# A change to a kernel

A Trainium2 kernel in raw Bass. Each change is traced through the code before it is run; then its result is given, and at the end why.

## The inputs

From the reference program:

~~~python
kernel_name = 'mk_macaron_d2_jaxref_r8_895da4'
~~~

The reference program's inputs, by name, type and shape:

~~~text
L0_attn_x: float32 [8, 256, 128]
L0_attn_qkv_w: float32 [384, 128]
L0_attn_qkv_b: float32 [384]
L0_attn_out_w: float32 [128, 128]
L0_attn_out_b: float32 [128]
L0_attn_decay_alpha: float32 [16]
L0_ffn_wqkv: float32 [2, 128, 1536]
L0_ffn_q_scale: float32 [2, 64]
L0_ffn_k_scale: float32 [2, 64]
L0_ffn_wo: float32 [2, 512, 128]
L0_ffn_ln_g: float32 [2, 128]
L0_ffn_ln_b: float32 [2, 128]
L0_ffn_w1: float32 [2, 128, 682]
L0_ffn_b1: float32 [2, 682]
L0_ffn_w2: float32 [2, 341, 128]
L0_ffn_b2: float32 [2, 128]
L1_attn_w_qkv: float32 [128, 384]
L1_attn_b_qkv: float32 [384]
L1_attn_w_gate: float32 [128, 128]
L1_attn_b_gate: float32 [128]
L1_attn_w_proj: float32 [128, 128]
L1_attn_b_proj: float32 [128]
L1_attn_ln_g: float32 [128]
L1_attn_ln_b: float32 [128]
L1_ffn_Ws1: float32 [128, 512]
L1_ffn_bs1: float32 [512]
L1_ffn_Ws2: float32 [256, 128]
L1_ffn_bs2: float32 [128]
L1_ffn_We1: float32 [12, 128, 768]
L1_ffn_be1: float32 [12, 768]
L1_ffn_We2: float32 [12, 384, 128]
L1_ffn_be2: float32 [12, 128]
L1_ffn_Wr: float32 [128, 12]
L1_ffn_br: float32 [12]
~~~

## The kernel

This version passes the check below. Parts that the changes do not touch are left out, as marked.

~~~python
from collections import namedtuple
from contextlib import ExitStack
import concourse.bass as bass
import itertools
import numpy as np
from concourse import mybir
F32 = mybir.dt.float32
U32 = mybir.dt.uint32
F16 = mybir.dt.float16
BF16 = mybir.dt.bfloat16
ALU = mybir.AluOpType
ACT = mybir.ActivationFunctionType
AX_X = mybir.AxisListType.X
P = 128
D = 128
NBATCH, SEQ = 8, 256
NT = NBATCH * SEQ // P
CH = 512
NCH = NT * P // CH
CT = CH // P
DEPTH, LH, LD, WIN = 2, 8, 64, 64
INNER = LH * LD
HID = int(D * 4 * 2 / 3)
HCH = [(0, 128), (128, 128), (256, HID - 256)]
QK_SCALE = 8.0
AH, AD, ABLK = 16, 8, 32
E, HS, HR, TAU = 12, 2 * D, 3 * D, 1.5
NEG = -1e25
LN_EPS, DEN_EPS = 1e-5, 1e-6
ARENA = 25002
NXT = (2 * NT * P) // P + E
NU = (2 * NT * P - P) // P + E
def quarter(q):
    return (NU - q + 3) // 4
V_BE1, V_BS1, V_B1, V_LG, V_LB, V_QKVB, V_LQKVB, V_LGATE, V_LNG, V_LNB, V_N = (
    0, 72, 76, 88, 90, 92, 95, 98, 99, 100, 101)
SEMS = """
inv_b stored inv_ps st_y2 st_y3 ld_x zeroed wt_ready ld_first ld_pe ld_late ld_w vec_ps ph_pe ph_act ph_dve
ph_pool x_new stats_raw stats_ready p_self rs_ready ln_done ln_ps q_ps k_ps v_ps vx1 sqk_done rq_ab rk_ab
qr_ready kadd_ready vx0 ssk_raw ss_ready rn_ready kr_ready qT_ps qT_ready kT_ps kT_ready v_ready sim_ready
mx_ready smax_ready exp_done rden_ready probs_ready pT_ps pT_ready pv_done o_ready y_ps x1_done m_stats m_raw
# ... lines 42 to 48 stand in the diff
Semaphores = namedtuple("Semaphores", SEMS)
def rotary_tables():
    f = np.float32
    half = np.arange(0, LD, 2, dtype=f)
    inv = f(1.0) / np.power(f(10000.0), half / f(LD)).astype(f)
    t = np.arange(SEQ, dtype=f)
    fr = (t[:, None] * inv[None, :]).astype(f)
    fr = np.concatenate([fr, fr], -1)
    base = ((half + f(0.4 * LD)) / f(1.4 * LD)).astype(f)
    power = ((t - SEQ // 2) / f(WIN // 2)).astype(f)
    sc = np.power(base[None, :].astype(f), power[:, None]).astype(f)
    sc = np.concatenate([sc, sc], -1)
    sign = np.concatenate([-np.ones(LD // 2, f), np.ones(LD // 2, f)])
    cos, sin = np.cos(fr).astype(f), np.sin(fr).astype(f) * sign
    tabs = np.stack([QK_SCALE * cos * sc, QK_SCALE * sin * sc, cos / sc, sin / sc]).astype(f)
    return np.ascontiguousarray(tabs.reshape(4, 2, P, LD).transpose(2, 0, 1, 3))
def constants():
    i, j = np.arange(P)[:, None], np.arange(P)[None, :]
    f = np.float32
    band0 = np.where((j <= i) & (i - j <= WIN), 0, NEG).astype(f)
    key1 = np.where(i < WIN, np.where(j < WIN, P + j, j), P + j)
    band1 = np.where((key1 <= i + P) & (i + P - key1 <= WIN), 0, NEG).astype(f)
    part = np.arange(P)
    g, r1, u = part // 32, part // 8 % 4, part % 8
    acon = np.zeros((P, 12 + 4 * AH), f)
    atab = np.zeros((P, 2, 4, SEQ), f)
    pos = np.arange(SEQ)
    blk, loc = pos // ABLK, pos % ABLK - ABLK // 2
    for r in range(4):
        acon[:, r] = r1 == r
        acon[:, 4 + r] = r1 == (r + 1) % 4
        acon[:, 8 + r] = r1 == (r + 2) % 4
        acon[part, 12 + r * AH + 4 * g + r] = 1
        for b in range(SEQ // ABLK):
            side = np.sign(blk - b)
            atab[(r1 == (r + 1) % 4) & (u == b), 0, r] = -(ABLK * abs(blk - b) + side * loc) * (side != 0)
            atab[(r1 == (r + 1) % 4) & (u == b), 1, r] = blk == b
            atab[(r1 == (r + 2) % 4) & (u == b), 0, r] = blk == b
            atab[(r1 == (r + 2) % 4) & (u == b), 1, r] = np.sign(b - blk) * loc
        atab[(r1 == (r + 3) % 4) & (u == 0), 1, r] = -1
    tri = (i <= j).astype(f)
# ... lines 90 to 104 left out
def build(nc, a, out):
    with ExitStack() as ctx:
# ... lines 107 to 123 left out
        vec = sb("vec", [P, V_N])
        mhalf = sb("mhalf", [P, NT])
        ebase = sb("ebase", [P, NT])
        qs_row = sb("qs_row", [P, DEPTH, LD])
        ks_row = sb("ks_row", [P, DEPTH, LD])
        b2_row = sb("b2_row", [P, DEPTH, D])
# ... lines 130 to 146 left out
        arena = sb("arena", [P, ARENA])
        def cut(start, *shape):
            n = int(np.prod(shape))
            assert start + n <= ARENA
            v = arena[:, start:start + n]
            names = "abcd"[:len(shape)]
            if len(shape) > 1:
                sizes = dict(zip(names[1:], shape[1:]))
                v = v.rearrange(f"p ({' '.join(names)}) -> p {' '.join(names)}", **sizes)
            return v
        wqkv = cut(18432, DEPTH, 3 * INNER)
        wo = cut(21504, DEPTH, 4, D)
        w1 = cut(22528, 2 * HID)
        w2 = cut(23210, DEPTH, 3, D)
        rtab = cut(23978, DEPTH, 4, 2, LD)
# ... lines 162 to 166 left out
        kT = [cut(n * 1024, 4, SEQ) for n in range(2)]
        qT = [cut(2048 + n * 1024, 4, SEQ) for n in range(2)]
        vv = [cut(4096 + n * 1024, 2, INNER) for n in range(2)]
        vx = [cut(6144 + n * 512, INNER) for n in range(2)]
        rab = cut(7168, 4, INNER)
        sq = cut(9216, 2, INNER)
        qr = cut(10240, INNER)
        kadd = cut(10752, INNER)
        kr = cut(11264, INNER)
# ... lines 176 to 181 left out
        sm = [sb(f"sm{n}", [P, 2, SEQ]) for n in range(2)]
# ... lines 183 to 193 left out
        gl = sb("gl", [P, 3, CH])
        act_b = sb("act_b", [P, 3, CH])
# ... lines 196 to 198 left out
        vs = cut(0, NT, AH, 32)
        qTa, kTa = cut(8192, NT * P), cut(10240, NT * P)
        qs, ks = cut(12288, 2, 4, SEQ), cut(14336, 2, 4, SEQ)
        atab = cut(16384, 2, 4, SEQ)
        apick = sb("apick", [P, 4, AH])
        acoef = sb("acoef", [P, 3, 4])
        aon = [x1b[:, :], xs[:, :]]
        aoT = [hn[:, :], hT2[:, :]]
        def flat(t):
            return t[:, :, :].rearrange("p a b -> p (a b)")
        gl_flat, act_flat = flat(gl), flat(act_b)
        mpad = act_flat[:, 0:1024].rearrange("p (r t c) -> p r t c", r=4, t=2)
        oraw = [v[:, 1024:1312].rearrange("p (r t g d) -> p r t g d", r=4, t=2, g=4)
                for v in (gl_flat, act_flat)]
        oT_flat = flat(oT)
        aos = [oT_flat[:, n * SEQ:(n + 1) * SEQ] for n in range(2)]
        arec = ss[:, :, :].rearrange("p a (b g) -> p (a b) g", g=4).rearrange("p (r t) g -> p r t g", t=2)
        def alphaD(h):
            return gl_flat[:, h * ABLK:(h + 1) * ABLK]
        def aP(n, g):
            k = 4 * (n % 2) + g
            return flat((sm[0], sm[1], pA[0], pA[1], pB[0], pB[1])[k]) if k < 6 else pT[k - 6][:, :]
        def halves(t):
            return [t[:, n * NT * E:(n + 1) * NT * E].rearrange("p (t e) -> p t e", e=E) for n in range(2)]
        oh = halves(flat(pA[0]))
        both, lg = halves(flat(pA[1]))
        tot, pre0 = halves(flat(pB[0]))
        pre1, place = halves(flat(pB[1]))
        prod, wtmp = halves(pT[0])
        need = pT[1][:, 0:E * NT].rearrange("p (e t) -> p e t", e=E)
        top = sb("top", [P, NT, 8])
        idx = sb("idx", [P, NT, 8], U32)
        idf = sb("idf", [P, NT, 2])
        rw = sb("rw", [P, NT, 4])
        wc = sb("wc", [P, 2, NT])
        wT = sb("wT", [P, CH])
        iota16 = sb("iota16", [P, NXT + P], F16)
        ntile = sb("ntile", [P, E])
        etile = sb("etile", [P, 2, E])
        ecmp = sb("ecmp", [P, NXT, E])
        tef = sb("tef", [P, 2, NXT])
        te = sb("te", [P, NXT], U32)
        posf = sb("posf", [P, 2, NT])
        pos = sb("pos", [P, 2, 2, NT], U32)
        posh = sb("posh", [P, 2, 2, NT])
        code = sb("code_sb", [P, 2, NT])
# ... lines 245 to 258 stand in the diff
        z0, z1 = flat(pB[0]), flat(pB[1])
        z2, noT = pT[0][:, :], pT[1][:, :]
        osb = sm[0][:, :, :].rearrange("p a (b d) -> p (a b) d", d=P)
        vA = [cut(E * 5 * HR, CT, D + 1), act_flat[:, 0:CT * (D + 1)].rearrange("p (t d) -> p t d", d=D + 1)]
        am = [flat(sm[1])[:, 0:384], cut(E * 5 * HR + 516, 384)]
        ndr = sb("ndr", [P, 2, CT])
        u_rows = nc.dram_tensor("u_rows", [NT * P, D], F32, kind="Internal").ap()
        y_rows = nc.dram_tensor("y_rows", [2 * NT * P + NXT * P, D], F32, kind="Internal").ap()
        block = ctx.enter_context(nc.Block())
        engines = ("pe", "act", "dve", "pool")
        done = {"pe": s.ph_pe, "act": s.ph_act, "dve": s.ph_dve, "pool": s.ph_pool}
        def phase_end(eng, me, k):
            eng.drain().then_inc(done[me], 1)
            for other in engines:
                if other != me:
                    eng.wait_ge(done[other], k)
            eng.sem_inc(s.passed, 1)
        def wait_apart(eng, sem, count):
            eng.wait_ge(sem, count)
            eng.sem_inc(s.passed, 1)
        def bc(ap, shape):
            return ap.broadcast_to(shape)
        def heads(ap):
            return ap.rearrange("p (h d) -> p h d", h=LH)
        def flipped(ap):
            return ap.rearrange("p (h a d) -> p h a d", h=LH, a=2)[:, :, ::-1, :]
        N_ZEROED = 3
        N_FIRST, N_PE, N_VEC, N_LATE = 4, 2, 26, 31
        def setup_sync(sp):
            def row(ap, n):
                return ap.rearrange("(o n) -> o n", o=1).broadcast_to([P, n])
            x_rows = a["L0_attn_x"].rearrange("b (t p) d -> p (b t) d", p=P)
            def x_chunk(c, sem):
                ts = slice(c * CT, (c + 1) * CT)
                sp.dma_start(X[:, ts, :], x_rows[:, ts, :]).then_inc(sem, 16)
            qkv = a["L0_ffn_wqkv"].rearrange("l k n -> k l n")
            x_chunk(0, s.ld_x)
            sp.dma_start(ident[:, :], a["ident"]).then_inc(s.ld_pe, 16)
            sp.dma_start(wqkv[:, 0, :], qkv[:, 0, :]).then_inc(s.ld_pe, 16)
            for c in range(1, NCH):
                x_chunk(c, s.ld_xr)
            first = [(rot[:, :, :, :], a["rot"])]
            for t, src in ((ks_row, a["L0_ffn_k_scale"]), (qs_row, a["L0_ffn_q_scale"])):
                first.append((t[:, :, :], src.rearrange("(o l) d -> o l d", o=1).broadcast_to([P, DEPTH, LD])))
# ... lines 303 to 309 left out
            vec_loads = [(vec_rows[V_BE1:V_BE1 + 72, :], a["L1_ffn_be1"].rearrange("e (c k) -> (e c) k", k=P)),
                         (vec_rows[V_BS1:V_BS1 + 4, :], a["L1_ffn_bs1"].rearrange("(c k) -> c k", k=P)),
# ... lines 312 to 317 left out
            for l in range(DEPTH):
# ... lines 319 to 330 left out
            late = [(b2_row[:, :, :], a["L0_ffn_b2"].rearrange("(o l) d -> o l d", o=1).broadcast_to([P, DEPTH, D])),
# ... lines 332 to 363 left out
        TABLES = {"k0": 1, "q0": 2, "casts": 3, "vec": 4, "l1": 5, "aw": 6}
# ... lines 365 to 380 left out
        def vec_out(dve):
            dve.wait_ge(s.vec_ps, 1)
            dve.tensor_copy(vec[:, :], BO[:, 0:V_N]).then_inc(s.wt_ready, 1)
            dve.wait_ge(s.wt_ready, TABLES["vec"])
            dve.tensor_scalar(vec[:, V_QKVB:V_QKVB + 1], vec[:, V_QKVB:V_QKVB + 1], AD ** -0.5, None, ALU.mult)
# ... lines 386 to 420 left out
        def xe_out(act, n, c, bank):
            w = NT * P // XE[n]
            act.wait_ge(s.ln_ps, XE_N[n] + c + 1)
            turned_out(act, uT[:, c * w:(c + 1) * w], bank[:, 0:w], True).then_inc(s.uT_ready, 1)
# ... lines 425 to 444 left out
        def lo_pe(pe, l, pb):
# ... lines 446 to 517 left out
            def pv(q):
# ... lines 519 to 524 left out
                if not n:
                    pe.wait_ge(s.wt_ready, TABLES["vec"])
                if n == 2 * NT:
                    pe.wait_ge(s.uT_ready, NCH + NBATCH)
# ... lines 529 to 642 left out
        def lo_act(act, l, pb):
# ... lines 644 to 670 left out
            def exps(q, x):
# ... lines 672 to 677 left out
                for u in range(4):
                    m = act.activation(pr[:, u * P:(u + 1) * P], BS[x][:, u * P:(u + 1) * P], ACT.Exp,
                                       bias=nb8[:, par, x, u:u + 1], scale=rn[:, q % 4, 0, 2 * u + x:2 * u + x + 1],
# ... lines 681 to 754 left out
        H = cut(14336, NT, D)
# ... lines 756 to 759 left out
        def ff_pe(pe, l, pb):
# ... lines 761 to 770 left out
            def up(b):
                pe.wait_ge(s.hT2_ready, hb + b + 1)
                for c, (h0, n) in enumerate(HCH):
                    if b:
                        pe.wait_ge(s.act_ready, 3 * (hb + b - 1) + c + 1)
                    elif c == 0:
                        pe.wait_ge(s.exp_done, 2 * (pb + 1) * NT)
                        pe.wait_ge(s.ld_w, 16 * (pb + 1))
# ... lines 779 to 826 left out
        def ff_dve(dve, l, pb, coef):
# ... lines 828 to 850 left out
            def act(b, c):
# ... lines 852 to 856 left out
                dve.scalar_tensor_tensor(act_of(b, c, n), MG[c][0:n, 0:SEQ], vec[0:n, r:r + 1], gl_of(b, c, n),
# ... lines 858 to 894 left out
        def ff_act(act, l, pb):
            hb = pb * NBATCH
            def gelu(b):
                for c, (h0, n) in enumerate(HCH):
                    act.wait_ge(s.up_ps, 3 * (hb + b) + c + 1)
                    r = l * 6 + V_B1 + 3 + c
                    act.activation(gl_of(b, c, n), MG[c][0:n, SEQ:2 * SEQ], ACT.Gelu, bias=vec[0:n, r:r + 1])\
                        .then_inc(s.gelu_done, 1)
            def h_out(b):
                act.wait_ge(s.hnT_ps, hb + b + 1)
                act.activation(hT2[:, :], MT[:, 0:SEQ], ACT.Identity, bias=vec[:, l + V_LB:l + V_LB + 1],
                               scale=vec[:, l + V_LG:l + V_LG + 1]).then_inc(s.hT2_ready, 1)
# ... lines 907 to 917 left out
        def ff_pool(pool, l, pb):
# ... lines 919 to 927 left out
            def bias(b):
# ... lines 929 to 934 left out
            def step(j):
                if 0 <= j + 2 < NBATCH:
                    h_power(j + 2)
                if 0 <= j < NBATCH:
                    bias(j)
# ... lines 940 to 942 left out
        def site_pe(pe, site, ph):
            lo0, ff0 = lo_pe(pe, 0, 2 * site), ff_pe(pe, 0, 2 * site)
            lo1, ff1 = lo_pe(pe, 1, 2 * site + 1), ff_pe(pe, 1, 2 * site + 1)
            if not site:
                pe.wait_ge(s.ld_pe, 16 * N_PE)
                xe_turned(pe, 0, 0, BO)
                pe.wait_ge(s.uT_ready, 1)
# ... lines 950 to 956 left out
                pe.wait_ge(s.uT_ready, 2)
# ... lines 958 to 960 left out
                pe.wait_ge(s.uT_ready, NCH)
# ... lines 962 to 1090 left out
        def site_act(act, site, ph):
# ... lines 1092 to 1155 left out
            if not site:
                act.wait_ge(s.alpha_ready, 2)
                act.activation(alpha_w[:, 2, :], alpha_w[:, 1, :], ACT.Ln, bias=1.0).then_inc(s.alpha_ready, 1)
# ... lines 1159 to 1196 left out
        def site_sync(sp, site):
            for l in range(DEPTH):
                pb = l + site * DEPTH
                if pb:
                    sp.wait_ge(s.up_ps, 3 * NBATCH * pb)
                sp.dma_start(w1[:, :], a["L0_ffn_w1"][l, :, :]).then_inc(s.ld_w, 16)
# ... lines 1203 to 1227 left out
        def ap_pe(pe, ph):
# ... lines 1229 to 1233 left out
            for c in range(NCH):
# ... lines 1235 to 1238 left out
                for k, bank in enumerate((bq, bk)):
                    m = pe.matmul(bank[:, :], awT[:, k, :], uT[:, c * CH:(c + 1) * CH], start=True, stop=True)
# ... lines 1241 to 1247 left out
        def ap_act(act, ph):
            act.preload_act_table(ACT.Exp)
            for c in range(NCH):
                cs = slice(c * CH, (c + 1) * CH)
                act.wait_ge(s.aq_ps, c + 1)
                act.activation(qTa[:, cs], B[4 * (c % 2)][:, :], ACT.Identity, bias=vec[:, V_QKVB:V_QKVB + 1],
                               scale=AD ** -0.5)
                act.activation(kTa[:, cs], B[4 * (c % 2) + 1][:, :], ACT.Identity,
                               bias=vec[:, V_QKVB + 1:V_QKVB + 2]).then_inc(s.aq_ready, 1)
            phase_end(act, "act", ph)
        def ap_dve(dve, ph):
# ... lines 1259 to 1262 left out
            dve.tensor_tensor(gl_flat[:, 0:AH * ABLK].rearrange("p (h d) -> p h d", h=AH),
# ... lines 1264 to 1299 left out
        def aa_pe(pe):
            def diagonal(banks, r, sem):
                for x in range(4):
                    for g in range(4):
                        m = pe.matmul(bass.AP(tensor=banks[g], offset=32 * x * 512 + 32 * x,
# ... lines 1305 to 1309 left out
            def sim(n):
# ... lines 1311 to 1322 left out
                if r == 1 and b > 2:
                    pe.wait_ge(s.uT_ready, NCH + b - 2)
# ... lines 1325 to 1476 left out
                if b > 1:
                    act.wait_ge(s.a_yps, b - 1)
                act.activation(aoT[b % 2], AS[2][:, 0:SEQ], ACT.Copy).then_inc(s.a_oTs, 1)
            def step(n):
                if n < NA:
                    exps(n, 0)
                if 0 <= n - 1 < NA:
                    pv_out(n - 1)
                if 0 <= n - 2 < NA:
                    o_out(n - 2)
                if n % 4 == 2 and n > 4:
                    o_turned_out(n // 4 - 1)
                if n % 4 == 3 and n > 8:
                    xe_out(act, 1, n // 4 - 2, AS[2])
                if n < NA:
                    exps(n, 1)
            return Aa(step)
        def strips(pool, b):
            cols = slice(b * SEQ, (b + 1) * SEQ)
            mask = bc(acon[:, 0:4].unsqueeze(2), [P, 4, SEQ])
            for k, (dst, src) in enumerate(((qs, qTa), (ks, kTa))):
                strip = dst[:, b % 2, :, :]
                pool.tensor_tensor(strip, bc(src[:, cols].unsqueeze(1), [P, 4, SEQ]), mask, ALU.mult)\
                    .then_inc(s.a_strip, 1)
                pool.wait_ge(s.a_strip, 4 * b + 2 * k + 1)
                pool.tensor_tensor(strip, strip, atab[:, k, :, :], ALU.add).then_inc(s.a_strip, 1)
        def ap_pool(pool, ph):
            pool.wait_ge(s.alpha_ready, 8)
            pool.wait_ge(s.aq_ready, 1)
            strips(pool, 0)
            phase_end(pool, "pool", ph)
        def aa_pool(pool):
            assert COEF[2] == 1.0
            pool.tensor_tensor(X[:, :, :], X[:, :, :], bc(ob_row[:, :].unsqueeze(1), [P, NT, D]), ALU.add)
            for b in range(1, NBATCH + 2):
                if b < NBATCH:
                    if b > 1:
                        pool.wait_ge(s.a_simT, SIMS * 4 * (b - 1))
                    strips(pool, b)
                if b > 2:
# ... lines 1517 to 1528 stand in the diff
        def sh_up(g):
            return B[1 + 2 * g], B[2 + 2 * g]
        XIN, XY, SH_OUT = B[0], (B[6], B[7]), B[5]
        XG_BANK, XA_BANK = (B[2], B[4]), (B[1], B[3])
        W_BANK = B[7]
        XGELU = [gl_flat[:, n * HR:(n + 1) * HR] for n in range(2)]
        XACT = [act_flat[:, n * HR:(n + 1) * HR] for n in range(4)]
        SH_AT = {2: 0, 5: 1}
        SH_ACT_AT = {5: 2, 8: 3}
        SH_LAST = (2, 3)
        OCT = 2
        LAG = 12
        OH_POOL = (3, 6)
        def oh_pool(m):
            return sum(1 for k in range(m) if k % 8 in OH_POOL)
        def r_pools(k0):
            return k0 * (2 + oh_pool(2 * NT))
        def oh_dve(m):
            return m - oh_pool(m)
        LD_X = (s.ld_x0, s.ld_x1, s.ld_x2, s.ld_x3, s.ld_x4, s.ld_x5, s.ld_x6, s.ld_x7)
        def x_loads(k0, buf):
            return k0 * (NU // XG + (buf < NU % XG))
        def expert(eng, n):
            return eng.value_load(te[0:1, n:n + 1], min_val=0, max_val=E - 1)
        def mx_pe(pe, k0):
            kc, base = k0 * NCH, k0 * NU
            def up(c, g):
                if c:
                    pe.wait_ge(s.s_a, 2 * (kc + c - 1) + g + 1)
                for half in range(2):
                    m = pe.matmul(sh_up(g)[half][:, :], ws1[:, (2 * half + g) * P:(2 * half + g + 1) * P],
                                  uT[:, c * CH:(c + 1) * CH], start=True, stop=True)
                m.then_inc(s.s_up, 1)
            def shared(c):
                pe.wait_ge(s.s_act, 2 * (kc + c) + 2)
                if c:
                    pe.wait_ge(s.s_tmp, kc + c)
                for j in range(CT):
                    js = slice(j * P, (j + 1) * P)
                    for k in range(2):
                        pe.matmul(SH_OUT[:, js], acts[:, c, k, js], ws2[:, k, :], start=(j == 0 and k == 0), stop=False,
                                  skip_group_check=True)
                if not c:
                    pe.wait_ge(s.r_wT, k0 + 1)
                pe.matmul(SH_OUT[:, :], wT[:, c * P:(c + 1) * P], be2[:, :, :].rearrange("p t d -> p (t d)"),
                          start=False, stop=True, skip_group_check=True).then_inc(s.s_dn, 1)
            def weights_turn():
                pe.wait_ge(s.r_w, k0 + 1)
                for c in range(NCH):
                    m = pe.transpose(W_BANK[:, c * P:(c + 1) * P],
                                     wts[:, c * CT:(c + 1) * CT, :].rearrange("p t e -> p (t e)"), ident[:, :])
                m.then_inc(s.r_wps, 1)
            def counts():
                pe.wait_ge(s.r_both, k0 + 1)
                flat_both = both.rearrange("p t e -> p (t e)")
                pe.matmul(RING_CUM[:, 0:NT * E], strict[:, :], flat_both, start=True, stop=True)
                pe.matmul(RING_CUM[:, 256:256 + NT * E], ones[:, :], flat_both, start=True, stop=True)\
                    .then_inc(s.r_cum, 1)
            def ring(m):
                pe.wait_ge(s.inv_b, k0 * oh_dve(2 * NT) + oh_dve(m + 1))
                if oh_pool(m + 1):
                    pe.wait_ge(s.r_pool, r_pools(k0) + 2 + oh_pool(m + 1))
                pe.matmul(RING_INV, ringA[:, m, :], ringB[:, m, :],
                          start=(m == 0), stop=(m == 2 * NT - 1)).then_inc(s.inv_ps, 1)
            def expert(n):
                return pe.value_load(te[0:1, bass.ds(n, 1)], min_val=0, max_val=E - 1)
            def x_turn(i, o, q):
                n, buf = 8 * i + 4 * o + q, 4 * o + q
                pe.wait_ge(LD_X[buf], 16 * (x_loads(k0, buf) + i + 1))
                if not (isinstance(i, int) and n == 0):
                    pe.wait_ge(s.x_T, base + n)
# ... lines 1600 to 1606 stand in the diff
                else:
                    pe.wait_ge(s.x_act, 3 * (base + n - 1))
                for half, bank in ((1, XG_BANK), (0, XA_BANK)):
                    for j in range(3):
                        m = pe.matmul(bank[q % 2][:, j * P:(j + 1) * P],
                                      we1[q][:, half * HR + j * P:half * HR + (j + 1) * P], xT[:, q, :],
                                      start=True, stop=True)
                    m.then_inc(s.x_up, 1)
            def x_down(i, o, q):
                n = 8 * i + 4 * o + q
                e = expert(n)
                pe.wait_ge(s.x_act, 3 * (base + n + 1))
                if isinstance(i, int) and n == 1:
                    pe.wait_ge(s.r_wT, k0 + 1)
                elif not (isinstance(i, int) and n == 0):
                    pe.wait_ge(s.x_y, base + n - 1)
                for j in range(3):
                    m = pe.matmul(XY[q % 2][:, 0:D], XACT[q][:, j * P:(j + 1) * P],
                                  we2[:, bass.ds(e * HR + j * D, D)], start=(j == 0), stop=(j == 2))
                m.then_inc(s.x_dn, 1)
            def group(i, o):
                for q in range(4):
                    n = 8 * i + 4 * o + q
                    if not (isinstance(i, int) and n >= NU):
                        x_up(i, o, q)
                    if q > 1:
                        x_down(i, o, q - 2)
                    elif o:
                        x_down(i, 0, q + 2)
                    elif not (isinstance(i, int) and i == 0):
                        x_down(i - 1, 1, q + 2)
                    if not (isinstance(i, int) and n + 2 >= NU):
                        k = 4 * o + q + 2
                        x_turn(i + k // 8, k % 8 // 4, k % 4)
                    if isinstance(i, int) and n in SH_AT:
                        shared(SH_AT[n])
            up(0, 0)
            up(0, 1)
            counts()
            for c in range(1, NCH):
                up(c, 0)
# ... lines 1648 to 1654 stand in the diff
            x_turn(0, 0, 1)
            weights_turn()
            for i in range(OCT):
                group(i, 0)
                group(i, 1)
            with pe.Fori(OCT, NU // 8) as i:
                group(i, 0)
                group(i, 1)
            group(NU // 8, 0)
            x_down(NU // 8, 0, 2)
            for c in SH_LAST:
                shared(c)
        def mx_act(act, k0):
            kc, base = k0 * NCH, k0 * NU
# ... lines 1669 to 1675 stand in the diff
                if n > 3:
                    act.wait_ge(s.x_up, 2 * (base + n - 3))
                act.activation(xT[:, n % 4, :], XIN[:, 0:P], ACT.Copy).then_inc(s.x_T, 1)
            def gelu(n, e):
                if n > 1:
                    act.wait_ge(s.x_act, 3 * (base + n - 1))
                act.wait_ge(s.x_up, 2 * (base + n) + 1)
                for j in range(3):
                    js = slice(j * P, (j + 1) * P)
                    act.activation(XGELU[n % 2][:, js], XG_BANK[n % 2][:, js], ACT.Gelu,
                                   bias=vec[:, bass.ds(e * 6 + (3 + j), 1)]).then_inc(s.x_gl, 1)
            def y_out(n):
                act.wait_ge(s.x_dn, base + n + 1)
                if n + k0 * NU > 3:
                    act.wait_ge((s.st_y0, s.st_y1, s.st_y2, s.st_y3)[n % 4], 16 * (quarter(n % 4) * k0 + n // 4))
                act.activation(yb[:, n % 4, :], XY[n % 2][:, 0:D], ACT.Copy).then_inc(s.x_y, 1)
            act.preload_act_table(ACT.Gelu)
            for c in range(NCH):
                for g in range(2):
                    hidden(c, g)
            act.wait_ge(s.r_pool, r_pools(k0) + 2)
            x_out(0)
            x_out(1)
            act.wait_ge(s.r_wps, k0 + 1)
            act.activation(wT[:, :], W_BANK[:, :], ACT.Copy).then_inc(s.r_wT, 1)
            for n in range(NU + 2):
                if n < NU:
                    gelu(n, expert(act, n))
                if n > 1:
                    y_out(n - 2)
                if n + 2 < NU:
                    x_out(n + 2)
        R_PLACES = 29
        R_STEPS = 43
        R_TILES = 22
        def mx_dve(dve, k0, coef):
            kc, base = k0 * NCH, k0 * NU
            taken = [k0 * R_STEPS]
            def done_(m):
                m.then_inc(s.r_self, 1)
# ... lines 1716 to 1732 left out
            def softmax():
                dve.wait_ge(s.r_pool, r_pools(k0) + 1)
# ... lines 1735 to 1743 left out
                dve.tensor_tensor(wts[:, :, 0:E], wts[:, :, 0:E], wtmp, ALU.add).then_inc(s.r_w, 1)
# ... lines 1745 to 1801 left out
            for m in range(2 * NT):
                n, t = m // NT, m % NT
                if t % 8 == 0:
                    dve.tensor_tensor(ringB[:, m:m + 8, :], bc(iota16[:, 0:NXT].unsqueeze(1), [P, 8, NXT]),
                                      bc(posh[:, 0, n, t:t + 8].unsqueeze(2), [P, 8, NXT]), ALU.is_equal)
                if m % 8 in OH_POOL:
                    continue
                dve.tensor_scalar(ringA[:, m, :], iota16[:, NXT:NXT + P], posh[:, 1, n, t:t + 1], code[:, n, t:t + 1],
                                  ALU.is_equal, ALU.mult).then_inc(s.inv_b, 1)
            dve.wait_ge(s.inv_ps, (k0 + 1) * 2 * NT)
            done_(dve.tensor_copy(inv[:, 0, :], RING_INV))
            own()
            done_(dve.scalar_tensor_tensor(inv[:, 1, :], inv[:, 0, :], -1.0, inv[:, 0, :], ALU.mult, ALU.max))
            done_(dve.tensor_scalar(inv[:, 2, :], inv[:, 0, :], 0.0, None, ALU.is_equal))
            done_(dve.tensor_scalar(inv[:, 4, :], inv[:, 0, :], 0.0, float(NT * P), ALU.is_lt, ALU.mult))
            own()
            done_(dve.tensor_scalar(inv[:, 3, :], inv[:, 1, :], -1.0, 0.0, ALU.add, ALU.max))
            own()
            dve.tensor_copy(inv_u[:, 0, :], inv[:, 3, :]).then_inc(s.r_tab, 1)
            softmax()
            done_(dve.tensor_tensor(inv[:, 2, :], inv[:, 2, :], slot[:, :], ALU.mult))
            done_(dve.tensor_tensor(inv[:, 4, :], inv[:, 4, :], inv[:, 3, :], ALU.add))
            own()
            done_(dve.tensor_tensor(inv[:, 4, :], inv[:, 4, :], inv[:, 2, :], ALU.add))
            own()
            dve.tensor_copy(inv_u[:, 1, :], inv[:, 4, :]).then_inc(s.r_tab, 1)
            for n in range(2):
                m = dve.tensor_scalar(wc[:, n, :], rw[:, :, 2 + n], coef, None, ALU.mult)
            done_(m)
            own()
            assert taken[0] == (k0 + 1) * R_STEPS, taken
            def act_in(n, e):
                if n > 3:
                    dve.wait_ge(s.x_dn, base + n - 3)
                dve.wait_ge(s.x_up, 2 * (base + n) + 2)
                for j in range(3):
                    js = slice(j * P, (j + 1) * P)
                    dve.wait_ge(s.x_gl, 3 * (base + n) + j + 1)
                    dve.scalar_tensor_tensor(XACT[n % 4][:, js], XA_BANK[n % 2][:, js], vec[:, bass.ds(e * 6 + j, 1)],
                                             XGELU[n % 2][:, js], ALU.add, ALU.mult).then_inc(s.x_act, 1)
# ... lines 1842 to 1858 stand in the diff
                    shared_act(SH_ACT_AT[n])
            for c in SH_LAST:
                shared_in(c)
        BACK = ((0, 1, 2, 3), (0, 1, 2, 3))
        def sums(k0, c):
            return 2 * NT + c * (CT + 1) if k0 else 2 * c * CT
        def wait_added(eng, k0, c):
            eng.wait_ge(s.x_sum, sums(k0, c) + (CT + 1 if k0 else 2 * CT))
        def gathered(n, c):
            return (U[:, :, :], uT[:, :].rearrange("p (t d) -> p t d", d=D))[n][:, c * CT:(c + 1) * CT, :]
        def add_experts(dve, k0, c):
            dve.wait_ge((s.gat0, s.gat1, s.gat2, s.gat3)[c], 16 * 2 * (k0 + 1))
            dve.wait_ge(s.s_tmp, NCH * (k0 + 1))
            for n in range(2):
                for t in range(c * CT, (c + 1) * CT):
                    if n:
                        dve.wait_ge(s.x_sum, sums(k0, c) + t - c * CT + 1)
                    dve.scalar_tensor_tensor(X[:, t, :], gathered(n, c)[:, t - c * CT, :], wc[:, n, t:t + 1], X[:, t, :],
                                             ALU.mult, ALU.add).then_inc(s.x_sum, 1)
        def scale_second(act, c):
            act.wait_ge((s.gat0, s.gat1, s.gat2, s.gat3)[c], 16 * 4)
            for t in range(CT):
                g = gathered(1, c)[:, t, :]
                m = act.activation(g, g, ACT.Identity, scale=wc[:, 1, c * CT + t:c * CT + t + 1])
            m.then_inc(s.x_scaled, 1)
        def add_last(dve, c):
            xc = X[:, c * CT:(c + 1) * CT, :]
            dve.wait_ge((s.gat0, s.gat1, s.gat2, s.gat3)[c], 16 * 4)
            dve.wait_ge(s.s_tmp, NCH * 2)
            for t in range(CT):
                dve.scalar_tensor_tensor(xc[:, t, :], gathered(0, c)[:, t, :], wc[:, 0, c * CT + t:c * CT + t + 1],
                                         xc[:, t, :], ALU.mult, ALU.add).then_inc(s.x_sum, 1)
            dve.wait_ge(s.x_scaled, c + 1)
            dve.wait_ge(s.x_sum, sums(1, c) + CT)
            dve.tensor_tensor(xc, xc, gathered(1, c), ALU.add).then_inc(s.x_sum, 1)
        def mx_pool(pool, k0):
            kc, base = k0 * NCH, k0 * NU
            def gather(n):
                if n >= XG:
                    pool.wait_ge(s.x_ps, base + n - XG + 1)
                pool.indirect_dma_start(xg[:, n % XG, :], None, u_rows[:, :],
                                        bass.IndirectOffsetOnAxis(ap=inv_u[:, 0, n:n + 1], axis=0))\
                    .then_inc(LD_X[n % XG], 16)
            def scatter(n):
                pool.wait_ge(s.x_y, base + n + 1)
                pool.indirect_dma_start(y_rows[:, :], bass.IndirectOffsetOnAxis(ap=inv_u[:, 1, n:n + 1], axis=0),
                                        yb[:, n % 4, :], None)\
                    .then_inc((s.st_y0, s.st_y1, s.st_y2, s.st_y3)[n % 4], 16)
            pool.wait_ge(s.r_m12, k0 + 1)
            pool.tensor_tensor(rw[:, :, 1], ebase[:, :], rw[:, :, 0], ALU.pow).then_inc(s.r_pool, 1)
            pool.wait_ge(s.r_self, k0 * R_STEPS + R_TILES)
            pool.tensor_scalar(tef[:, 1, :], tef[:, 0, :], float(E - 1), 0.0, ALU.min, ALU.add).then_inc(s.p_self, 1)
            pool.wait_ge(s.p_self, next(p_own))
            pool.tensor_copy(te[:, :], tef[:, 1, :]).then_inc(s.r_pool, 1)
            pool.wait_ge(s.r_self, k0 * R_STEPS + R_PLACES)
            for m in range(2 * NT):
                if m % 8 in OH_POOL:
                    n, t = m // NT, m % NT
                    pool.tensor_scalar(ringA[:, m, :], iota16[:, NXT:NXT + P], posh[:, 1, n, t:t + 1],
                                       code[:, n, t:t + 1], ALU.is_equal, ALU.mult).then_inc(s.r_pool, 1)
            pool.wait_ge(s.r_tab, 2 * k0 + 1)
            pool.wait_ge(s.stored, 16 * (k0 + 1))
            for n in range(NU + LAG):
                if n < NU:
                    gather(n)
                if n == LAG:
                    pool.wait_ge(s.r_tab, 2 * k0 + 2)
                if n >= LAG:
                    scatter(n - LAG)
        N_EW = 3
        def mx_sync(sp, k0):
            base = k0 * NU
            if not k0:
                sp.wait_ge(s.x1_done, 4 * NT)
                sp.wait_ge(s.ld_w, 16 * 2 * DEPTH)
                for n in range(N_EW):
# ... lines 1935 to 1949 stand in the diff
                for n in range(2):
                    dst = (U[:, :, :], uT[:, :].rearrange("p (t d) -> p t d", d=D))[n][:, c * CT:(c + 1) * CT, :]
                    r0 = (n * NT + c * CT) * P
                    sp.dma_start(dst, y_rows[r0:r0 + CT * P, :].rearrange("(t p) d -> p t d", p=P))\
                        .then_inc((s.gat0, s.gat1, s.gat2, s.gat3)[c], 16)
        LA_SUM = LA_T = NCH + NBATCH
        LA_RS = LA_LN = NCH + 3 * NBATCH
        LA_X = 3 * NBATCH
        LB_T, LB_G, LB_Q, LB_K, LB_V, LB_A, LB_N, LB_X = (B[4], B[5]), (B[2], B[3]), B[0], B[1], B[3], (B[4], B[5]), (B[6], B[7]), B[2]
        def la_chunk(v, c):
            return v[:, c * CH:(c + 1) * CH]
        def la_pe(pe, ph):
            def turned(c):
                pe.wait_ge(s.ln_done, LA_LN + c + 1)
                if c > 1:
                    pe.wait_ge(s.uT_ready, LA_T + c - 1)
                for j in range(CT):
                    m = pe.transpose(LB_T[c % 2][:, j * P:(j + 1) * P], U[:, c * CT + j, :], ident[:, :])
                m.then_inc(s.ln_ps, 1)
            def gate_proj(c):
                pe.wait_ge(s.uT_ready, LA_T + c + 1)
                if c > 1:
                    pe.wait_ge(s.n_gate, c - 1)
                pe.matmul(LB_G[c % 2][:, :], ngate[:, :], la_chunk(uT, c), start=True, stop=True).then_inc(s.n_gps, 1)
            def k_proj(c):
                if c:
                    pe.wait_ge(s.n_k, c)
                pe.matmul(LB_K[:, :], nqkv[:, D:2 * D], la_chunk(uT, c), start=True, stop=True).then_inc(s.n_kps, 1)
            def q_proj(c):
                if c:
                    pe.wait_ge(s.n_qf, c)
                pe.matmul(LB_Q[:, :], nqkv[:, 0:D], la_chunk(uT, c), start=True, stop=True).then_inc(s.n_qps, 1)
            def v_proj(c):
                if c:
                    pe.wait_ge(s.n_v, c)
                else:
                    pe.wait_ge(s.n_gate, NCH)
                for j in range(CT):
                    t = c * CT + j
                    m = pe.matmul(LB_V[:, j * P:(j + 1) * P], uT[:, t * P:(t + 1) * P], nqkv[:, 2 * D:3 * D],
# ... lines 1990 to 2025 left out
            def x_turned(c):
                pe.wait_ge(s.ln_done, LA_LN + NCH + c + 1)
                if c:
                    pe.wait_ge(s.uT_ready, LA_T + NCH + c)
# ... lines 2030 to 2032 left out
            def logits(c):
                pe.wait_ge(s.uT_ready, LA_T + NCH + c + 1)
# ... lines 2035 to 2072 left out
        def la_act(act, ph):
            def normed(c):
                act.wait_ge(s.ln_ps, LA_T + c + 1)
                act.activation(la_chunk(uT, c), LB_T[c % 2][:, :], ACT.Identity, bias=vec[:, V_LNB:V_LNB + 1],
                               scale=vec[:, V_LNG:V_LNG + 1]).then_inc(s.uT_ready, 1)
            def gates(c):
                act.wait_ge(s.n_gps, c + 1)
                act.activation(la_chunk(gate, c), LB_G[c % 2][:, :], ACT.Sigmoid, bias=vec[:, V_LGATE:V_LGATE + 1])\
                    .then_inc(s.n_gate, 1)
            def exps(c):
# ... lines 2083 to 2088 left out
                act.activation(z0[:, :], LB_Q[:, :], ACT.Relu, bias=labias[:, 1:2], scale=-1.0).then_inc(s.n_neg, 1)
# ... lines 2090 to 2104 left out
            def x_out(c):
                act.wait_ge(s.ln_ps, LA_T + NCH + c + 1)
                act.activation(la_chunk(uT, c), LB_X[:, :], ACT.Copy).then_inc(s.uT_ready, 1)
# ... lines 2108 to 2124 left out
        def la_dve(dve, ph):
            bq, bk = (vec[:, V_LQKVB + k:V_LQKVB + k + 1] for k in range(2))
# ... lines 2127 to 2144 left out
            def gated(c):
# ... lines 2146 to 2149 left out
                dve.scalar_tensor_tensor(kf[c % 2][:, :], LB_K[:, :], bk, la_chunk(gate, c), ALU.add, ALU.mult)\
# ... lines 2151 to 2296 left out
_INS = ["L0_attn_x", "L0_attn_qkv_w", "L0_attn_qkv_b", "L0_attn_out_w", "L0_attn_out_b", "L0_attn_decay_alpha",
# ... lines 2298 to 2300 left out
        "L1_ffn_bs2", "L1_ffn_We1", "L1_ffn_be1", "L1_ffn_We2", "L1_ffn_be2", "L1_ffn_Wr", "L1_ffn_br"]
# ... lines 2302 to 2316 left out
~~~

## The check

Each version is built for the chip and then run in the instruction-level simulator with its race detector on. The run must end, and the outputs must be finite and agree with the reference within bounds. A version can fail by a data race, a semaphore race, a deadlock, NaN or inf, wrong values, a read of memory that it has not written, or a refusal by the build. The simulator fills memory that was never written with NaN and refuses most reads of bytes that still belong to an earlier tile.

## Change 1, to the kernel above

~~~diff
--- before.py
+++ after.py
@@ -42,7 +42,7 @@
 m_rs hn_ready hnT_ps hT2_ready up_ps gelu_done act_ready dn_ps x1b_ready x2_ready xT_ps xT_done aq_ps av_ps
 aq_ready av_ready a_strip a_sim a_mx a_mT a_add a_simT a_exp a_pv a_pvs a_oT a_oraw a_norm a_nT a_oTs a_yps
 alpha_ready r_lg r_self r_m12 r_pool r_both r_cum r_wps r_wT s_up s_act s_dn s_tmp ld_x0 ld_x1 st_y0 st_y1
-x_ps x_T x_gl x_act x_dn x_y gat0 gat1 x_sum passed ld_x2 ld_x3 ld_e0 ld_e1 ld_e2 ld_e3 r_w s_a uT_ready x_up
+x_ps x_T x_gl x_act x_dn x_y gat0 gat1 x_sum passed ld_x2 ld_x3 x_w r_w s_a uT_ready x_up
 r_tab h_ld n_gps n_gate n_kps n_k n_neg n_exp n_kf n_qps n_qf n_vps n_v n_att n_am n_num n_den n_rec n_o
 n_oT_ps n_oT n_yps gat2 gat3 ld_xr ld_x4 ld_x5 ld_x6 ld_x7 p_sum x_scaled
 """.split()
@@ -245,14 +245,14 @@
         slot = sb("slot_sb", [P, NXT])
         inv = sb("inv", [P, 5, NXT])
         inv_u = sb("inv_u", [P, 2, NXT], U32)
-        ringA = arena[:, 7168:7168 + NT * P].bitcast(F16).rearrange("p (r c) -> p r c", r=2 * NT)
+        ringA = arena[:, 18624:18624 + NT * P].bitcast(F16).rearrange("p (r c) -> p r c", r=2 * NT)
         ringB = arena[:, 17920:17920 + NT * NXT].bitcast(F16).rearrange("p (r c) -> p r c", r=2 * NT)
         strict = sb("strict_sb", [P, P])
         ones = sb("ones", [P, P])
         br_row = sb("br_row", [P, E])
         yb = stg
         we2 = cut(E * 2 * HR, E * HR)
-        gate = cut(3072, NT * P)
+        gate = cut(E * 3 * HR, NT * P)
         labias = sb("labias", [P, 2])
         qf = [flat(pA[0]), gl_flat[:, 0:CH]]
         kf = [flat(pA[1]), gl_flat[:, CH:2 * CH]]
@@ -1517,12 +1517,14 @@
                     xe_power(pool, 1, b - 3)
         MX_AT = E * 3 * HR
         acts = cut(MX_AT, NCH, 2, CH)
-        sh_a = cut(3072, NCH, 2, CH)
+        sh_a = ((cut(22528, CH), cut(22528 + CH, CH)), (cut(22528 + 2 * CH, CH), cut(22528 + 3 * CH, CH)),
+                (flat(sm[0]), flat(sm[1])), (oT_flat, gl_flat[:, 2 * HR:2 * HR + CH]))
         XG = 8
         xg = cut(MX_AT + 7168, XG, D)
         xT = cut(MX_AT + 7168 + XG * D, 4, P)
         WB = 4
-        we1 = [cut(n * 2 * HR, 2 * HR) for n in range(WB)]
+        we1_all = cut(0, E * 2 * HR)
+        we1 = [cut(17920 + n * 2 * HR, 2 * HR) for n in range(WB)]
         RING_LG = B[0][:, 0:NT * E]
         RING_CUM = B[6]
         RING_INV = B[0][:, 256:256 + NXT]
@@ -1600,7 +1602,7 @@
                 pe.transpose(XIN[:, 0:P], xg[:, buf, :], ident[:, :]).then_inc(s.x_ps, 1)
             def x_up(i, o, q):
                 n = 8 * i + 4 * o + q
-                pe.wait_ge((s.ld_e0, s.ld_e1, s.ld_e2, s.ld_e3)[q], 16 * (quarter(q) * k0 + 2 * i + o + 1))
+                pe.wait_ge(s.x_w, base + n + 1)
                 pe.wait_ge(s.x_T, base + n + 1)
                 if isinstance(i, int) and n < 2:
                     pe.wait_ge(s.s_a, 2 * (kc + NCH))
@@ -1648,7 +1650,7 @@
                 up(c, 1)
             for m in range(2 * NT):
                 ring(m)
-            pe.wait_ge(s.ld_w, 16 * (2 * DEPTH + N_EW))
+            pe.wait_ge(s.ld_w, 16 * (2 * DEPTH + 2 * N_EW))
             pe.wait_ge(s.r_pool, r_pools(k0) + 2)
             pe.wait_ge(s.r_tab, 2 * k0 + 1)
             x_turn(0, 0, 0)
@@ -1669,7 +1671,7 @@
             def hidden(c, g):
                 act.wait_ge(s.s_up, 2 * (kc + c) + g + 1)
                 act.activation(acts[:, c, g, :], sh_up(g)[1][:, :], ACT.Gelu, bias=vec[:, V_BS1 + 2 + g:V_BS1 + 3 + g])
-                act.activation(sh_a[:, c, g, :], sh_up(g)[0][:, :], ACT.Identity, bias=vec[:, V_BS1 + g:V_BS1 + g + 1])\
+                act.activation(sh_a[c][g], sh_up(g)[0][:, :], ACT.Identity, bias=vec[:, V_BS1 + g:V_BS1 + g + 1])\
                     .then_inc(s.s_a, 1)
             def x_out(n):
                 act.wait_ge(s.x_ps, base + n + 1)
@@ -1842,17 +1844,30 @@
             def shared_act(c):
                 for g in range(2):
                     dve.wait_ge(s.s_a, 2 * (kc + c) + g + 1)
-                    dve.tensor_tensor(acts[:, c, g, :], acts[:, c, g, :], sh_a[:, c, g, :], ALU.mult).then_inc(s.s_act, 1)
+                    dve.tensor_tensor(acts[:, c, g, :], acts[:, c, g, :], sh_a[c][g], ALU.mult).then_inc(s.s_act, 1)
             def shared_in(c):
                 xc = X[:, c * CT:(c + 1) * CT, :]
                 dve.wait_ge(s.s_dn, kc + c + 1)
                 dve.scalar_tensor_tensor(xc, SH_OUT[:, :].rearrange("p (t d) -> p t d", t=CT), coef, xc,
                                          ALU.mult, ALU.add).then_inc(s.s_tmp, 1)
+            def weights(n, e):
+                if n >= WB:
+                    dve.wait_ge(s.x_up, 2 * (base + n - WB + 1))
+                w = we1_all[:, bass.ds(e * (2 * HR), 2 * HR)]
+                dve.tensor_tensor(we1[n % WB], w, w, ALU.max).then_inc(s.x_w, 1)
             dve.wait_ge(s.r_pool, r_pools(k0) + 2)
-            shared_act(0)
-            shared_act(1)
+            dve.wait_ge(s.ld_w, 16 * (2 * DEPTH + 2 * N_EW))
+            held = {}
+            for n in range(WB - 1):
+                held[n] = expert(dve, n)
+                weights(n, held[n])
+                if n:
+                    shared_act(n - 1)
             for n in range(NU):
-                act_in(n, expert(dve, n))
+                act_in(n, held.pop(n))
+                if n + WB - 1 < NU:
+                    held[n + WB - 1] = expert(dve, n + WB - 1)
+                    weights(n + WB - 1, held[n + WB - 1])
                 if n - 2 in SH_AT:
                     shared_in(SH_AT[n - 2])
                 if n in SH_ACT_AT:
@@ -1935,15 +1950,10 @@
                     e0, e1 = 4 * n, 4 * n + 4
                     sp.dma_start(we2[:, e0 * HR:e1 * HR].rearrange("k (c n) -> k c n", n=D),
                                  a["L1_ffn_We2"][e0:e1].rearrange("e (c k) n -> k (e c) n", k=P)).then_inc(s.ld_w, 16)
+                    sp.dma_start(we1_all[:, e0 * 2 * HR:e1 * 2 * HR].rearrange("k (e n) -> k e n", e=4),
+                                 a["L1_ffn_We1"][e0:e1].rearrange("e k n -> k e n")).then_inc(s.ld_w, 16)
             sp.wait_ge(s.ln_done, (LN_AT[3] + NBATCH, LA_LN + 2 * NCH)[k0])
             sp.dma_start(u_rows.rearrange("(t p) d -> p t d", p=P), U[:, :, :]).then_inc(s.stored, 16)
-            sp.wait_ge(s.r_pool, r_pools(k0) + 2)
-            for n in range(NU):
-                if n >= WB:
-                    sp.wait_ge(s.x_up, 2 * (base + n - WB + 1))
-                e = expert(sp, n)
-                sp.dma_start(we1[n % WB], a["L1_ffn_We1"][bass.ds(e, 1), :, :].rearrange("o k n -> k (o n)"))\
-                    .then_inc((s.ld_e0, s.ld_e1, s.ld_e2, s.ld_e3)[n % WB], 16)
             for q, sem in enumerate((s.st_y0, s.st_y1, s.st_y2, s.st_y3)):
                 sp.wait_ge(sem, 16 * quarter(q) * (k0 + 1))
             for c in BACK[k0]:
~~~

### Trace

1. The hunks in order.
 - Semaphores: `ld_e0..ld_e3` go, `x_w` comes.
 - `ringA` moves from arena 7168 to 18624; `gate` moves from 3072 to 13824.
 - `sh_a` becomes eight pieces: four at 22528..24576, then `sm[0]`, `sm[1]`, `oT_flat`, `gl_flat[:, 768:1280]`.
 - New `we1_all` at 0..9216; the four `we1` slots move to 17920..20992.
 - PE `x_up` waits on `x_w`; the PE `ld_w` target becomes 16*(4+6)=160.
 - ACT `hidden` and DVE `shared_act` use `sh_a[c][g]`.
 - DVE gains `weights`, a `ld_w` wait and the `held` registers.
 - SP loads all of We1 once and drops its per-tile loop and its `r_pool` wait.

2. Arena map during the expert phase, in floats. E=12, HR=384, NT=16, NXT=44, NU=31+12=43. `we1_all` is 0..9216, `we2` 9216..13824, `acts` 13824..17920, `ringB` 17920..18624, `ringA` 18624..20672, `we1` 17920..20992, `xg` 20992..22016, `xT` 22016..22528, `sh_a` 22528..24576. The limit is 25002. The only overlap is `we1` on the two rings. No SBUF tensor is added.

3. Does a `weights` write hit a ring that PE still reads? `weights(0)` fills 17920..18688, all of `ringB` and the head of `ringA`. Earlier on the same DVE stream stands `dve.wait_ge(s.inv_ps, (k0 + 1) * 2 * NT)`, and each of the 32 ring matmuls increments `inv_ps`. Pool's `ringA` writes precede it too, because PE's `ring(m)` waited on `r_pool` for them. That wait closes it.

4. In the second round, do ring writes hit weights being read? DVE's `act_in(42)` of round 0 waits `x_up >= 2*42+2 = 86`, which is every up matmul of that round. DVE writes `ringB` later. Pool writes `ringA` only after `r_self >= 43+29`, which DVE raises later still. Ordered. In round 0 the moved `ringA` lies on `wqkv` (18432..21504), which only `lo` projections read; DVE and Pool come there after consuming those results.

5. Counting `x_w`. One increment per `weights`, 43 per round, and `base` is 0 or 43. DVE does n=0,1,2 ahead, then `act_in(0)`, `weights(3)`, and so on; the last is `act_in(39)`, `weights(42)`. PE at tile n waits `base+n+1`. In the Fori i runs 2..4, so tiles 16..39, and `group(5,0)` takes 40..42. Slot `q` equals n%4, as `we1[n % WB]`. Only DVE increments `x_w`.

6. Slot reuse: `dve.wait_ge(s.x_up, 2 * (base + n - WB + 1))`. For n=4 the target is 2, both halves of tile 0. For n=20 it is 34, tiles 0..16. For n=42, 78, tiles 0..38. `x_up` is incremented on the last matmul of each half, and the Trainium skill's TensorE page says matmuls complete in program order. Closed.

7. Can DVE and PE block each other? `x_up(2)` needs x_w 3, given before any `act_in`. Then `x_down(0)` needs `x_act` 3 from `act_in(0)`, which needs `x_up` 2 and `x_gl`; both come from tile 0. `x_up(3)` needs `weights(3)`, which follows `act_in(0)` and has no reuse wait. In mid run `weights(n+3)` wants tile n-1 done, and `act_in(n)` already waited for tile n. `shared(0)` after tile 2 needs `s_act` 2, raised in the preamble after `weights(1)`. `shared(1)` after tile 5 needs 4, raised after `weights(2)`. `shared_act(2)` and `(3)` after `act_in(5)` and `act_in(8)` precede `SH_LAST`. No cycle.

8. Load counts. `ld_w` gets 64 from the four `w1` loads, then six loads bring 160; both PE and DVE wait for 160. SP waits for 64 before issuing them, so `ff`'s `ld_w` targets (at most 64) cannot be met by the new DMAs. The `we1_all` destination and source are both k by 4 by 768.

9. Does the early load overwrite live data at 0..9216? SP waits `x1_done >= 64` and `ld_w >= 64`. The visible tenants are `kT`, `qT`, `vv`, `vx`, `rab` (for `lo`) and `vs`, `qTa` (for `aa`). 64 is 16 tiles for each of four `lo` blocks, so the final `lo` has given its last residual, which depends on scores, values and rotated keys. The visible feed-forward buffers are `H` at 14336, `w1`, `w2`, `gl`, `act_b`. `aa` turns x for `lo` n=1 (`uT_ready` to NCH+NBATCH), so it precedes the final `lo`. The `x1_done` increment is left out; nothing printed puts a later reader at 0..9216.

10. Does `we1_all` survive the linear-attention phase until round 1, given that it is loaded only when `not k0`? Printed buffers there are `gate` (13824..15872), `vA[0]` (23040..23556), `am[1]` (23556..23940), and the pA, pB, pT, sm, gl, act pieces. None is below 9216. The old `gate` at 3072 would have struck it; it moved.

11. `gate` on `acts`: ACT's sigmoid waits `n_gps`, from a PE matmul after PE's `shared(3)`, the last reader of `acts`. In round 1 ACT writes `acts` after `s_up`; PE issues that after the matmuls that consumed the gated keys. Ordered as printed.

12. `sh_a` pieces. Under 22528..24576 lie `w1`, `w2` and part of `rtab` in round 0, and `vA[0]`, `am[1]` in round 1. ACT writes after `s_up`, which follows all earlier PE readers; `rtab` belongs to `lo`, finished. `sm[0]`, `sm[1]` are 2*256=512 wide. `gl_flat` 768..1280 lies beyond `XGELU` (0..768) and within 1536. `oT_flat` has at least two pieces of 256; its allocation is left out. Does ACT overwrite a piece that DVE still reads? Each piece is written once a round and DVE waits `s_a`. The next write in round 1 comes after `s_act`, `shared` and the attention phase.

13. The copy itself: `tensor_tensor(we1[n % WB], w, w, ALU.max)` has two fp32 SBUF inputs, both from partition 0, so the two-quadrant hazard of the skill's VectorE page does not arise; max(w,w)=w. The offset `e*768` with e at most 11 ends at 9216. `te` is covered by the `r_pool` wait standing before the first `expert(dve, n)`. Up to four loaded registers are live in `held`; each is popped once, and the printed lines give no register limit.

14. SP after its loop is gone. It reaches the `st_y` waits sooner. These need every scatter, each after `x_y`, `x_dn`, and so after PE's reads of `uT`; Pool's gathers follow `stored`, so `U` has been read as well. The gathers back into `U` and `uT` remain ordered.

15. Forecast: no printed line yields a fault. The riskiest access is the early DMA into 0..9216, closed by `sp.wait_ge(s.x1_done, 4 * NT)`; next is the `we1` write over the rings, closed by the `inv_ps` wait. What remains open is the left-out lines and register pressure on DVE. A pass is expected.

Verdict before the run: it passes the check (chance of passing: 79 in 100).

### Result

The version passed the check.

## Why change 1 passed

A near version failed with a data race:

~~~text
RaceCondition: Single-core race (core 0)
WRITE(arena) without proper synchronization with prior op READ(arena) which is PE instruction #6080, but this WRITE is only synchronized with PE instructions through #6067.
Prior Instruction I-8594 :  PE Matmult wait:S[inv_b]>=1 out=[dt.float32@bank0_set+256:[[512, 128], [1, 44]]] in=[dt.float16@arena_set+35840:[[50004, 128], [1, 44]], dt.float16@arena_set+37216:[[50004, 128], [1, 128]]] start_tensor_calc=True stop_tensor_calc=False tile_size=(128, 128) tile_position=(0, 0)  update:S[inv_ps]++1
[cut]
~~~

From that version to this one:

~~~diff
--- before.py
+++ after.py
@@ -246,5 +246,5 @@
         inv = sb("inv", [P, 5, NXT])
         inv_u = sb("inv_u", [P, 2, NXT], U32)
-        ringA = arena[:, 18608:18608 + NT * P].bitcast(F16).rearrange("p (r c) -> p r c", r=2 * NT)
+        ringA = arena[:, 18624:18624 + NT * P].bitcast(F16).rearrange("p (r c) -> p r c", r=2 * NT)
         ringB = arena[:, 17920:17920 + NT * NXT].bitcast(F16).rearrange("p (r c) -> p r c", r=2 * NT)
         strict = sb("strict_sb", [P, P])
~~~

The version holds because the moved ring abuts its neighbour exactly. `ringB` takes `NT * NXT` = 16*44 = 704 floats from 17920, so it ends at 18624, where `ringA` now starts.

The near version put `ringA` at 18608. Its row 0 (fp16 offset 37216 in the message) then shared 32 fp16 elements with `ringB` row 31, which spans 37204 to 37248. DVE fills `ringB` eight rows at a time, between `ringA` rows, and waits for `inv_ps` only after the whole loop. The unordered WRITE is therefore likely the group at m=24, rows 24 to 31, after PE's `ring(0)` was released by `inv_b>=1`. The message names the read fully but gives only `arena` for the writer.

In the kernel before the change `ringA` lay at 7168 to 9216, far from `ringB`, so no wait was needed. The deciding rule comes from the code and the message: overlapping bytes need an ordering, and nothing in that loop orders a DVE write after a ring matmul.

The later overlay, `we1` on both rings, is ordered: `dve.wait_ge(s.inv_ps, (k0 + 1) * 2 * NT)` stands ahead of the `weights` copies.

On a chip. No chip run of this version is shown, and a pass in the simulator leaves that open.

The trace in hindsight. The forecast was right. Step 2 decided it, by listing `ringB` 17920..18624 and `ringA` 18624..20672 as adjacent; step 3 closed the `we1` overlay on them through `inv_ps`. Neither asked what an overlap of the rings would do.

Step 13 is false in "Up to four loaded registers are live in `held`": the preamble stores three, and each trip pops one before adding one, so `held` never exceeds three. Step 4's "later still" is wrong if it means after the `ringB` writes: the ring loop raises no `r_self` and the `inv_ps` wait after it needs Pool's rows, so DVE raises that count before the loop. It still comes after `act_in(42)`, so the order holds.

Step 4's claim that DVE and Pool reach the old `wqkv` bytes after its readers, step 9's reading of `x1_done` and `uT_ready`, and step 12's width of `oT_flat` rested partly on left-out lines. The pass settles these, and the register doubt, for the simulator and build only.

To carry over. When a scratch buffer is moved next to another in a hand-cut arena, compute the neighbour's end in the same unit from its shape. If the two overlap at all, check whether any wait orders the interleaved fills against the reads.
